# Two transformer-style layers: top-k-weighted attention, expert mixtures, selective state-space scan

A Trainium2 kernel in raw Bass, and a series of changes to it. Each change is traced through the code, then its result is given.

One loop of 8 trips takes a batch item's rows into `xr`, runs `attention`, `mixture0`, `mamba` and `mixture1` on them, and stores `xr` to `out`. Inside it, loops over score tiles, softmax tiles, expert pairs and state pairs issue matmuls and transposes on `pe` into eight PSUM tensors, table functions on `act`, most elementwise work, reductions and scans on `dve`, and a few elementwise ops on `pool`, while `sp` issues the DMAs. Each engine or DMA stream has a `Counter` whose semaphore starts at `BIAS` and rises with each instruction passed to `did`; `after` turns tokens into waits, `carried` refers to the previous trip, and `fence` makes the four compute engines and `SP` wait for all four engine counts. SBUF is tight, so several tensors are views of others: `CT`, `OT` and `WT` lie in `wj[0]`, `one_row` in `wj[1]`, and mamba's columns in `wmask`. The program is built twice, the first pass measuring each loop's counter steps and marks for the second.

## The inputs

The reference program's inputs, by name, type and shape:

~~~text
L0_attn_x: float32 [8, 512, 128]
L0_attn_Wq: float32 [128, 128]
L0_attn_bq: float32 [128]
L0_attn_Wk: float32 [128, 128]
L0_attn_bk: float32 [128]
L0_attn_Wv: float32 [128, 128]
L0_attn_bv: float32 [128]
L0_attn_Wo: float32 [128, 128]
L0_attn_bo: float32 [128]
L0_attn_conv_w: float32 [8, 1, 3]
L0_attn_conv_b: float32 [8]
L0_ffn_g1: float32 [128]
L0_ffn_be1: float32 [128]
L0_ffn_mix_w: float32 [128, 128]
L0_ffn_mix_b: float32 [128]
L0_ffn_g2: float32 [128]
L0_ffn_be2: float32 [128]
L0_ffn_router_w: float32 [128, 8]
L0_ffn_w1: float32 [8, 128, 512]
L0_ffn_b1: float32 [8, 512]
L0_ffn_w2: float32 [8, 512, 128]
L0_ffn_b2: float32 [8, 128]
L0_c: float32 [8, 128]
L0_wmod: float32 [128, 768]
L1_attn_in_proj_w: float32 [512, 128]
L1_attn_conv_w: float32 [256, 1, 4]
L1_attn_conv_b: float32 [256]
L1_attn_x_proj_w: float32 [288, 256]
L1_attn_dt_proj_w: float32 [256, 256]
L1_attn_dt_proj_b: float32 [256]
L1_attn_A_log: float32 [256, 16]
L1_attn_D: float32 [256]
L1_attn_out_proj_w: float32 [128, 256]
L1_ffn_router_w: float32 [128, 8]
L1_ffn_router_b: float32 [8]
L1_ffn_w_c_fc: float32 [8, 128, 512]
L1_ffn_b_c_fc: float32 [8, 1, 512]
L1_ffn_w_gate: float32 [8, 128, 512]
L1_ffn_b_gate: float32 [8, 1, 512]
L1_ffn_w_c_proj: float32 [8, 512, 128]
L1_ffn_b_c_proj: float32 [8, 1, 128]
L1_c: float32 [8, 128]
L1_wmod: float32 [128, 768]
~~~

## The kernel

This version passes the check below.

~~~python
from contextlib import ExitStack, contextmanager
import numpy as np
import concourse.bass as bass
from concourse import mybir
from concourse.alu_op_type import AluOpType as ALU
F32, BF16, F16 = mybir.dt.float32, mybir.dt.bfloat16, mybir.dt.float16
ACT = mybir.ActivationFunctionType
AX = mybir.AxisListType
B, S, D = 8, 512, 128
P = 128
NT = S // P
HEADS, HD = 8, 16
TOPK = int(S * 0.2)
SCALE = 0.25 * 1.25
W_LO, W_HI = 25.0, 31.0
E, F = 8, 512
FC = F // P
DI, NS = 256, 16
DC = DI // P
CAP = int(1.2 * 2 * S // E)
LN_EPS = 1e-5
BIG = 1e30
Q_PART = (0, 0, 1, 1, 0, 2, 1, 2)
K_PART = (0, 1, 0, 1, 2, 0, 2, 1)
LOG1P = (0.99999999, -0.49999893, 0.3332971, -0.24951616, 0.19663274, -0.15269667, 0.10543624, -0.05637361,
         0.01954253, -0.00317606)
BIAS = 1024
class Token:
    def __init__(self, sem, value, order):
        self.sem, self.value, self.order = sem, value, order
class Counter:
    def __init__(self, prog, name, eng, sem, unit):
        self.prog, self.name, self.eng, self.sem, self.unit = prog, name, eng, sem, unit
        self.n = BIAS
        self.idle = prog.idle.setdefault(str(eng), None) or prog.ctx.enter_context(prog.nc.semaphore("s_idle_" + name))
        prog.idle[str(eng)] = self.idle
    def at(self, n, back=0):
        v = order = n
        for k, f in enumerate(self.prog.frames):
            step = f["steps"].get(self.name, 0)
            if step:
                v = f["reg"] * step + v
            if back and k == len(self.prog.frames) - 1:
                v = v - step * back
                order = order - step * back
        return Token(self.sem, v, order)
    def last(self):
        return self.at(self.n)
    def did(self, ins):
        ins.then_inc(self.sem, self.unit)
        self.n += self.unit
        return self.at(self.n)
    def after(self, *tokens):
        tokens = sorted((t for t in tokens if t is not None), key=lambda t: t.order)
        tokens = list({id(t.sem): t for t in tokens}.values())
        for t in tokens:
            self.eng.wait_ge(t.sem, t.value)
        if any(not isinstance(t.value, int) for t in tokens):
            self.eng.sem_inc(self.idle, 1)
class Prog:
    def __init__(self, nc, steps, marks):
        self.nc, self.frames, self.steps, self.marks = nc, [], steps, marks
        self.new_steps, self.new_marks = {}, {}
        self.ctx = ExitStack()
        self.counters = {}
        self.idle = {}
    def counter(self, name, eng, unit=1):
        c = Counter(self, name, eng, self.ctx.enter_context(self.nc.semaphore("s_" + name)), unit)
        self.counters[name] = c
        return c
    @contextmanager
    def loop(self, name, trips):
        with self.nc.Fori(0, trips) as reg:
            start = {k: c.n for k, c in self.counters.items()}
            self.frames.append({"reg": reg, "steps": self.steps.get(name, {}), "name": name, "start": start})
            yield reg
            steps = {k: c.n - start[k] for k, c in self.counters.items()}
            self.new_steps[name] = steps
            self.frames.pop()
        for k, c in self.counters.items():
            c.n = start[k] + steps[k] * trips
    def mark(self, name, counter):
        f = self.frames[-1]
        self.new_marks[(f["name"], name)] = counter.n - f["start"][counter.name]
    def carried(self, name, counter):
        f = self.frames[-1]
        off = self.marks.get((f["name"], name), 0)
        return counter.at(f["start"][counter.name] + off, back=1)
def build_program(nc, A, out, steps=None, marks=None, stop=None, nb=B):
    G = Prog(nc, steps or {}, marks or {})
    with G.ctx:
        emit(nc, G, A, out, stop, nb)
    return G.new_steps, G.new_marks
def emit(nc, G, A, out, stop, nb):
    sb = lambda name, shape, dt=F32: G.ctx.enter_context(nc.sbuf_tensor(name, shape, dt))
    ps = lambda name, shape, dt=F32: G.ctx.enter_context(nc.psum_tensor(name, shape, dt))
    pe, act, dve, pool, sp = nc.tensor, nc.scalar, nc.vector, nc.gpsimd, nc.sync
    PE, ACTE, DVE, POOL = (G.counter(n, e) for n, e in (("pe", pe), ("act", act), ("dve", dve), ("pool", pool)))
    LOAD = G.counter("load", sp, 16)
    XIN = G.counter("xin", sp, 16)
    OUT = G.counter("out", sp, 16)
    HOP = G.counter("hop", sp, 16)
    WCP = [G.counter(f"wcp{u}", sp, 16) for u in range(2)]
    WGT = [G.counter(f"wgt{s}", sp, 16) for s in range(2)]
    WGU = [G.counter(f"wgu{s}", sp, 16) for s in range(2)]
    SP = G.counter("sp", sp)
    engines = (PE, ACTE, DVE, POOL)
    def fence():
        marks_ = [c.last() for c in engines]
        for c in engines + (SP,):
            for m in marks_:
                c.after(m)
    for c in G.counters.values():
        c.eng.sem_inc(c.sem, BIAS)
    nc.all_engine_barrier()
    ident = sb("ident", [P, P]); ones_block = sb("ones_block", [P, P])
    onehot = sb("onehot", [32, 32, P], BF16)
    zero_bf = sb("zero_bf", [P, S], BF16)
    iota_rev = sb("iota_rev", [P, NT, E])
    halfs = sb("halfs", [P, NT])
    wts = {}
    def load(name, shape, src):
        wts[name] = sb("w_" + name, shape)
        LOAD.did(sp.dma_start(wts[name][:], src))
        return wts[name]
    for n in ("Wq", "Wk", "Wv", "mix_w", "WoA", "WoB", "Wo"):
        load(n, [P, P], A[n])
    for n in ("bq", "bk", "bv", "bo", "g1", "be1", "g2", "be2", "mix_b", "attn_cb"):
        load(n, [P, 1], A[n])
    load("attn_cw", [P, 3], A["attn_cw"])
    load("router0", [P, E], A["router0"]); load("router1", [P, E], A["router1"])
    load("router1_b", [P, E], A["router1_b"])
    load("b1T", [P, E * FC], A["b1T"]); load("bfcT", [P, E * FC], A["bfcT"]); load("bgT", [P, E * FC], A["bgT"])
    load("b2", [E, D], A["b2"]); load("bproj", [E, D], A["bproj"])
    load("in_projT", [P, 2 * DI], A["in_projT"])
    load("m_cw", [P, DC, 4], A["m_cw"]); load("m_cb", [P, DC], A["m_cb"]); load("m_D", [P, DC], A["m_D"])
    load("x_projT", [P, DC, DI + 2 * NS], A["x_projT"])
    load("dt_projT", [P, DC, DI], A["dt_projT"]); load("dt_b", [P, DC], A["dt_b"])
    load("A_log", [P, DC, NS], A["A_log"])
    load("out_projT", [P, DC, D], A["out_projT"])
    load("cT", [P, 2, B], A["cT"])
    W1 = [sb(f"W1_{s}", [P, F]) for s in range(2)]; W2 = [sb(f"W2_{s}", [P, FC, D]) for s in range(2)]
    WF = [sb(f"WF_{s}", [P, F]) for s in range(2)]; WG = [sb(f"WG_{s}", [P, F]) for s in range(2)]
    WP = [sb(f"WP_{s}", [P, FC, D]) for s in range(2)]
    def load_expert0(s, e):
        WGT[s].did(sp.dma_start(W1[s][:], A["w1"][e])); WGT[s].did(sp.dma_start(W2[s][:], A["w2"][e]))
    def load_expert1(s, e):
        for t, n in ((WF, "wfc"), (WG, "wgate"), (WP, "wproj")):
            WGU[s].did(sp.dma_start(t[s][:], A[n][e]))
    for s in range(2):
        load_expert0(s, s); load_expert1(s, s)
    xr = sb("xr", [P, NT, D])
    nrm = sb("nrm", [P, NT, D]); stats = sb("stats", [P, NT, 6]); mv = sb("mv", [P, NT, 2])
    rstd = sb("rstd", [P, NT]); vpe = sb("vpe", [P, NT])
    hT = sb("hT", [P, S])
    c0 = sb("c0", [P, S]); c1 = sb("c1", [P, S]); c2 = sb("c2", [P, S])
    modT = [sb(f"modT{l}", [P, B, 6]) for l in range(2)]
    mb = sb("mb", [P, 2, 6])
    gbo = sb("gbo", [P, 1]); bo2 = sb("bo2", [P, 1])
    stA = sb("stA", [P, B, 6]); sgn = sb("sgn", [P, B, 6])
    QT = sb("QT", [P, S]); KT = sb("KT", [P, S])
    parts = sb("parts", [P, 3, S], BF16)
    qk = sb("qk", [P, 2, HEADS, S], BF16)
    qs, ks = qk[:, 0], qk[:, 1]
    Vp = sb("Vp", [P, NT, HEADS, 32])
    QW = HEADS * (P + HD)
    Qpad = sb("Qpad", [P, NT, 3, QW], BF16)
    wmask = sb("wmask", [P, NT, HEADS, S], BF16)
    best = sb("best", [P, 13, 8])
    m01 = [sb(f"m01_{i}", [P, S], BF16) for i in range(2)]
    pool_pad = sb("pool_pad", [P, S + 2])
    wj = [sb(f"wj{u}", [P, HEADS, S], BF16) for u in range(2)]
    w_lo = sb("w_lo", [P, S], BF16)
    mx = sb("mx", [P, HEADS]); nmx = sb("nmx", [P, HEADS]); rsum = sb("rsum", [P, HEADS]); rrec = sb("rrec", [P, HEADS])
    rexp = sb("rexp", [P, HEADS, 32]); och = sb("och", [P, 2, P]); ctx_ = sb("ctx", [P, 2, S])
    sm = {n: sb("sm_" + n, [P, NT, E]) for n in ("lg", "p", "t", "oh1", "oh2", "pw1", "pw2", "c")}
    sv = {n: sb("sv_" + n, [P, NT]) for n in ("m", "s", "r", "v1", "v2", "p1", "p2")}
    wjf = [t[0:E].rearrange("p h t -> p (h t)").bitcast(F32) for t in wj]
    CT, OT, WT = (wjf[0][:, n * S:(n + 1) * S] for n in range(3))
    one_row = wjf[1][:, 0:2 * S]
    rows4 = qk[0:E].rearrange("p a h t -> p (a h t)").bitcast(F32).rearrange("p (n c t) -> p n c t", n=4, c=2)
    ohT, pwT, cum, tmpT = (rows4[:, n] for n in range(4))
    cpart = sb("cpart", [32, 3, S], BF16); dpart = sb("dpart", [E, S], BF16); cres = sb("cres", [32, S])
    sil = [sb(f"sil{i}", [P, S]) for i in range(2)]; gat = [sb(f"gat{i}", [P, S]) for i in range(2)]
    hfc = [sb(f"hfc{i}", [P, S]) for i in range(2)]; hg = [sb(f"hg{i}", [P, S]) for i in range(2)]
    cbs = [sb(f"cbs{i}", [P, S]) for i in range(2)]
    junk = c0
    hst = [sb(f"hst{i}", [P, 1]) for i in range(2)]
    yst = sb("yst", [P, E]); ystT = sb("ystT", [E, D])
    xpad = [sb(f"xpad{k}", [P, 3 + S]) for k in range(DC)]
    cols = wmask[:].rearrange("p j h t -> p (j h t)").bitcast(F32).rearrange("p (n k t) -> p n k t", n=8, k=DC)
    xi, sz, din, dl, dtx, yz = (cols[:, n] for n in range(6))
    Aneg = sb("Aneg", [P, DC, NS])
    bB = cbs
    dA, dBx = sil, gat
    hs = hfc; hc = hg
    zc, prob = sil, gat
    pT = [t[:].rearrange("p (a b) -> p a b", b=P) for t in hfc]
    S_ = [ps(f"ps_S{i}", [P, S]) for i in range(2)]
    T_ = [ps(f"ps_T{i}", [P, NT, P]) for i in range(2)]
    Y_ = [ps(f"ps_Y{i}", [P, S]) for i in range(2)]
    M_ = [ps(f"ps_M{i}", [P, S]) for i in range(2)]
    fence()
    for e in (PE, ACTE, DVE, POOL):
        e.after(LOAD.last())
    t = POOL.did(pool.memset(ident[:], 0.0)); POOL.after(t)
    POOL.did(pool.affine_select(out=ident[:], in_=ident[:], compare_op=ALU.not_equal, fill=1.0, base=0,
                                pattern=[[-1, P]], channel_multiplier=1))
    t = POOL.did(pool.memset(onehot[:], 0.0)); POOL.after(t)
    POOL.did(pool.affine_select(out=onehot[:], in_=onehot[:], compare_op=ALU.not_equal, fill=1.0, base=0,
                                pattern=[[-1, 32], [0, P]], channel_multiplier=1))
    t = POOL.did(pool.memset(ones_block[:], 1.0 / (S * W_LO))); POOL.after(t)
    ob = ones_block[:].rearrange("p (g d) -> p g d", d=HD)
    t = POOL.did(pool.affine_select(out=ob, in_=ob, compare_op=ALU.is_ge, fill=0.0, base=0,
                                    pattern=[[-HD, HEADS], [0, HD]], channel_multiplier=1)); POOL.after(t)
    POOL.did(pool.affine_select(out=ob, in_=ob, compare_op=ALU.is_ge, fill=0.0, base=HD - 1,
                                pattern=[[HD, HEADS], [0, HD]], channel_multiplier=-1))
    POOL.did(pool.memset(zero_bf[:], 0.0))
    POOL.did(pool.memset(halfs[:], -0.5))
    POOL.did(pool.memset(w_lo[:], W_LO))
    for e in range(E):
        DVE.did(dve.memset(iota_rev[:, :, e:e + 1], float(E - e)))
    for tz in (Vp, Qpad, pool_pad, xpad[0], xpad[1], rexp):
        DVE.did(dve.memset(tz[:], 0.0))
    ACTE.did(act.activation(wts["cT"][:], wts["cT"][:], ACT.Silu))
    ACTE.did(act.activation(Aneg[:], wts["A_log"][:], ACT.Exp))
    fence()
    DVE.did(dve.tensor_scalar(Aneg[:], Aneg[:], -1.0, None, ALU.mult))
    for l in range(2):
        wm = gat[0]
        for j in range(6):
            fence()
            LOAD.did(sp.dma_start(wm[:, 0:P], A["wmod"][l, :, j * P:(j + 1) * P]))
            PE.after(LOAD.last())
            t = PE.did(pe.matmul(M_[0][:, 0:B], wm[:, 0:P], wts["cT"][:, l, :], start=True, stop=True))
            DVE.after(t)
            DVE.did(dve.tensor_copy(modT[l][:, :, j:j + 1], M_[0][:, 0:B]))
    fence()
    for l in range(2):
        for j in (1, 4):
            DVE.after(DVE.did(dve.tensor_scalar(modT[l][:, :, j:j + 1], modT[l][:, :, j:j + 1], 1.0, None, ALU.add)))
        t = DVE.did(dve.tensor_scalar(sgn[:], modT[l][:], 0.0, 2.0, ALU.is_ge, ALU.mult)); DVE.after(t)
        t = DVE.did(dve.tensor_scalar(sgn[:], sgn[:], 1.0, None, ALU.subtract)); DVE.after(t)
        t = DVE.did(dve.tensor_tensor(stA[:], modT[l][:], sgn[:], ALU.mult)); DVE.after(t)
        t = DVE.did(dve.tensor_scalar(stA[:], stA[:], 0.25, None, ALU.max)); DVE.after(t)
        for j in (2, 5):
            t = DVE.did(dve.tensor_tensor(modT[l][:, :, j:j + 1], stA[:, :, j:j + 1], sgn[:, :, j:j + 1], ALU.mult))
        DVE.after(t)
    t = PE.did(pe.matmul(M_[1][:, 0:1], wts["Wo"][:], wts["bv"][:], start=True, stop=True)); DVE.after(t)
    DVE.did(dve.tensor_tensor(bo2[:], M_[1][:, 0:1], wts["bo"][:], ALU.add))
    DVE.did(dve.tensor_scalar(wts["bq"][:], wts["bq"][:], SCALE, None, ALU.mult))
    fence()
    def layer_norm(src, scale, shift, dst):
        for j in range(NT):
            t = DVE.did(dve.bn_stats(stats[:, j, :], src[:, j, :]))
        DVE.after(t)
        for j in range(NT):
            t = DVE.did(dve.bn_aggr(mv[:, j, :], stats[:, j, :]))
        DVE.after(t)
        t = DVE.did(dve.tensor_scalar(vpe[:], mv[:, :, 1], LN_EPS, None, ALU.add))
        POOL.after(t)
        t = POOL.did(pool.tensor_tensor(rstd[:], vpe[:], halfs[:], ALU.pow))
        DVE.after(t)
        for j in range(NT):
            t = DVE.did(dve.tensor_scalar(nrm[:, j, :], src[:, j, :], mv[:, j, 0:1], rstd[:, j:j + 1],
                                          ALU.subtract, ALU.mult))
            PE.after(t)
            t = PE.did(pe.transpose(T_[0][:, j, :], nrm[:, j, :], ident[:]))
        ACTE.after(t)
        ACTE.did(act.activation(dst[:], T_[0][:].rearrange("p a b -> p (a b)"), ACT.Identity, bias=shift, scale=scale))
        fence()
    def add_to_rows(src):
        for j in range(NT):
            t = PE.did(pe.transpose(T_[1][:, j, :], src[:, j * P:(j + 1) * P], ident[:]))
        DVE.after(t)
        DVE.did(dve.tensor_tensor(xr[:], xr[:], T_[1][:], ALU.add))
        fence()
    def split(src, dst, res):
        t = DVE.did(dve.tensor_copy(dst[:, 0, :], src)); DVE.after(t)
        t = DVE.did(dve.tensor_tensor(res, src, dst[:, 0, :], ALU.subtract)); DVE.after(t)
        t = DVE.did(dve.tensor_copy(dst[:, 1, :], res)); DVE.after(t)
        return DVE.did(dve.tensor_tensor(dst[:, 2, :], res, dst[:, 1, :], ALU.subtract))
    def stack(dst, order):
        for c in engines:
            SP.after(c.last())
        t = HOP.did(sp.dma_start(A["bounce"].rearrange("a p t -> p a t"), parts[:])); SP.after(t)
        for c, part in enumerate(order):
            t = HOP.did(sp.dma_start(dst[c * HD:(c + 1) * HD, :, :], A["bounce"][part].rearrange("(h d) t -> d h t", d=HD)))
        SP.after(t)
        for c in engines:
            c.after(t)
    def close_sum(psum):
        PE.did(pe.matmul(psum[:], zero_bf[:, 0:P], zero_bf[:], start=False, stop=True))
    def attention(b):
        layer_norm(xr, mb[:, 0, 1:2], mb[:, 0, 0:1], hT)
        t = PE.did(pe.matmul(S_[0][:], wts["Wq"][:], hT[:], start=True, stop=True))
        ACTE.after(t)
        ACTE.did(act.activation(QT[:], S_[0][:], ACT.Identity, bias=wts["bq"][:], scale=SCALE))
        t = PE.did(pe.matmul(S_[1][:], wts["Wk"][:], hT[:], start=True, stop=True))
        ACTE.after(t)
        ACTE.did(act.activation(KT[:], S_[1][:], ACT.Identity, bias=wts["bk"][:]))
        for j in range(NT):
            t = PE.did(pe.matmul(M_[0][:, j * P:(j + 1) * P], hT[:, j * P:(j + 1) * P], wts["Wv"][:], start=True, stop=True))
        DVE.after(t)
        for j in range(NT):
            DVE.did(dve.tensor_copy(Vp[:, j, :, 0:HD], M_[0][:, j * P:(j + 1) * P].rearrange("p (h d) -> p h d", d=HD)))
        fence()
        split(KT[:], parts, c0[:])
        stack(ks, K_PART)
        split(QT[:], parts, c0[:])
        stack(qs, Q_PART)
        for j in range(NT):
            t = PE.did(pe.transpose(T_[0][:, j, :], QT[:, j * P:(j + 1) * P], ident[:]))
        DVE.after(t)
        qrow = T_[0][:].rearrange("p j (h d) -> p j h d", d=HD)
        qres = c0[:].rearrange("p (j h d) -> p j h d", j=NT, d=HD)
        pad = [Qpad[:, :, a, :].rearrange("p j (h x) -> p j h x", h=HEADS)[:, :, :, 0:HD] for a in range(3)]
        for j in range(NT):
            t = DVE.did(dve.tensor_copy(pad[0][:, j], qrow[:, j]))
        DVE.after(t)
        for j in range(NT):
            t = DVE.did(dve.tensor_tensor(qres[:, j], qrow[:, j], pad[0][:, j], ALU.subtract))
        DVE.after(t)
        for j in range(NT):
            t = DVE.did(dve.tensor_copy(pad[1][:, j], qres[:, j]))
        DVE.after(t)
        for j in range(NT):
            t = DVE.did(dve.tensor_tensor(pad[2][:, j], qres[:, j], pad[1][:, j], ALU.subtract))
        PE.did(pe.matmul(Y_[0][:], zero_bf[:, 0:P], zero_bf[:], start=True, stop=False))
        fence()
        emphasis(b)
        close_sum(Y_[0])
        fence()
        t = DVE.did(dve.tensor_tensor(c0[:], KT[:], Y_[0][:], ALU.mult)); PE.after(t)
        t = PE.did(pe.matmul(M_[0][:], ones_block[:], c0[:], start=True, stop=True)); ACTE.after(t)
        t = ACTE.did(act.activation(pool_pad[:, 1:S + 1], M_[0][:], ACT.Copy)); DVE.after(t)
        cw = wts["attn_cw"]
        t = DVE.did(dve.tensor_scalar(c0[:], pool_pad[:, 0:S], cw[:, 0:1], wts["attn_cb"][:], ALU.mult, ALU.add)); DVE.after(t)
        t = DVE.did(dve.scalar_tensor_tensor(c1[:], pool_pad[:, 1:S + 1], cw[:, 1:2], c0[:], ALU.mult, ALU.add)); DVE.after(t)
        t = DVE.did(dve.scalar_tensor_tensor(c2[:], pool_pad[:, 2:S + 2], cw[:, 2:3], c1[:], ALU.mult, ALU.add)); DVE.after(t)
        t = DVE.did(dve.tensor_tensor(c1[:], KT[:], c2[:], ALU.mult)); DVE.after(t)
        split(c1[:], parts, c0[:])
        stack(ks, K_PART)
        fence()
        with G.loop("softmax", NT // 2) as j2:
            fence()
            for u in range(2):
                WCP[u].did(sp.dma_start(wj[u][:], wmask[:, bass.ds(j2 * 2 + u, 1)].rearrange("p a h t -> p (a h) t")))
            for u in range(2):
                DVE.after(WCP[u].last())
                softmax_tile(j2 * 2 + u, wj[u])
        fence()
        for k, w in ((0, "WoA"), (1, "WoB")):
            t = PE.did(pe.matmul(M_[0][:], wts[w][:], ctx_[:, k, :], start=k == 0, stop=k == 1))
        ACTE.after(t)
        t = ACTE.did(act.activation(c0[:], M_[0][:], ACT.Identity, bias=gbo[:], scale=mb[:, 0, 2:3]))
        PE.after(t)
        add_to_rows(c0)
    def emphasis(b):
        with G.loop("tiles", NT * HEADS // 2) as i2:
            for u in range(2):
                i = i2 * 2 + u
                h, j = i % HEADS, i // HEADS
                PE.after(G.carried(f"z{u}", ACTE), G.carried(f"m{u}", DVE))
                t = PE.did(pe.matmul(S_[u][:], qs.rearrange("p h t -> p (h t)")[:, bass.ds(h * S + j * P, P)],
                                     ks[:, bass.ds(h, 1), :].rearrange("p a t -> p (a t)"), start=True, stop=True))
                ACTE.after(t, G.carried(f"r{u}", DVE))
                t = ACTE.did(act.activation(zc[u][:], S_[u][:], ACT.Copy)); G.mark(f"z{u}", ACTE)
                DVE.after(t)
                for r in range(13):
                    t = DVE.did(dve.max(best[:, r, :], zc[u][:])); DVE.after(t)
                    if r < 12:
                        t = DVE.did(dve.match_replace(zc[u][:], best[:, r, :], zc[u][:], -BIG)); DVE.after(t)
                G.mark(f"r{u}", DVE)
                DVE.after(G.carried(f"w{u}", POOL))
                rank = TOPK - 96 - 1
                t = DVE.did(dve.tensor_scalar(m01[u][:], S_[u][:], best[:, 12, rank:rank + 1], W_HI - W_LO, ALU.is_ge, ALU.mult)); G.mark(f"m{u}", DVE)
                POOL.after(t)
                wt = wmask[:].rearrange("p j h t -> p (j h) t")[:, bass.ds(i, 1), :].rearrange("p a t -> p (a t)")
                t = POOL.did(pool.tensor_tensor(wt, m01[u][:], w_lo[:], ALU.add)); G.mark(f"w{u}", POOL)
                PE.after(t)
                for a in range(3):
                    PE.did(pe.matmul(Y_[0][:], Qpad[:].rearrange("p j a c -> p (j a c)")[:, bass.ds(j * (3 * QW) + h * P + a * QW, P)],
                                     wt, start=False, stop=False))
    def softmax_tile(j, w):
        jS = j * P
        p_tok = {}
        def scores(h):
            u = h % 2
            PE.after(p_tok.get(("t", h - 2)) if h >= 2 else None)
            t = PE.did(pe.matmul(S_[u][:], qs[:, h, bass.ds(jS, P)], ks[:, h, :], start=True, stop=True))
            DVE.after(t, p_tok.get(("e", h - 2)))
            tt = DVE.did(dve.tensor_tensor_reduce(sil[u][:], S_[u][:], w[:, h, :],
                                                 1.0 / W_LO, -BIG, ALU.mult, ALU.max, mx[:, h:h + 1]))
            p_tok["t", h] = tt
            DVE.after(tt)
            t = DVE.did(dve.tensor_scalar(nmx[:, h:h + 1], mx[:, h:h + 1], -1.0, None, ALU.mult))
            ACTE.after(t, p_tok.get(("x", h - 2)))
            p_tok["e", h] = ACTE.did(act.activation(prob[u][:], sil[u][:], ACT.Exp, bias=nmx[:, h:h + 1], accum_out=rsum[:, h:h + 1]))
        def context(h):
            u = h % 2
            PE.after(p_tok["e", h], p_tok.get(("c", h - 2)))
            for kc in range(NT):
                t = PE.did(pe.transpose(T_[u][:, kc, :], prob[u][:, kc * P:(kc + 1) * P], ident[:]))
            p_tok["x", h] = t
            ACTE.after(t, p_tok.get(("v", h - 2)))
            t = ACTE.did(act.activation(pT[u], T_[u][:], ACT.Copy)); p_tok["c", h] = t
            PE.after(t)
            a, o = h // 4, 32 * (h % 4)
            for kc in range(NT):
                t = PE.did(pe.matmul(Y_[a][o:o + 32, 0:P], Vp[:, kc, h, :], pT[u][:, kc, :], start=kc == 0, stop=kc == NT - 1))
            p_tok["v", h] = t
        fence()
        scores(0)
        for h in range(1, HEADS):
            scores(h)
            context(h - 1)
        context(HEADS - 1)
        t = ACTE.last(); DVE.after(t)
        t = DVE.did(dve.reciprocal(rrec[:], rsum[:])); DVE.after(t)
        for d in range(HD):
            t = DVE.did(dve.tensor_copy(rexp[:, :, d:d + 1], rrec[:].rearrange("p (h a) -> p h a", a=1)))
        PE.after(t)
        for a in range(2):
            t = PE.did(pe.transpose(M_[a][:, 0:P], rexp[:, 4 * a:4 * a + 4, :].rearrange("p h d -> p (h d)"), ident[:]))
        DVE.after(t)
        for a in range(2):
            t = DVE.did(dve.tensor_copy(och[:, a, :], M_[a][:, 0:P]))
        DVE.after(t)
        for a in range(2):
            DVE.did(dve.tensor_tensor(ctx_[:, a, bass.ds(jS, P)], Y_[a][:, 0:P], och[:, a, :], ALU.mult))
    def bcast(v):
        return v[:].rearrange("p (j a) -> p j a", a=1).broadcast_to([P, NT, E])
    def first_max(src, oh, vmax, scratch):
        t = DVE.did(dve.tensor_reduce(vmax[:], src[:], AX.X, ALU.max)); DVE.after(t)
        t = DVE.did(dve.tensor_tensor(scratch[:], src[:], bcast(vmax), ALU.is_equal)); DVE.after(t)
        t = DVE.did(dve.tensor_tensor(scratch[:], scratch[:], iota_rev[:], ALU.mult)); DVE.after(t)
        t = DVE.did(dve.tensor_reduce(sv["m"][:], scratch[:], AX.X, ALU.max)); DVE.after(t)
        t = DVE.did(dve.tensor_tensor(oh[:], scratch[:], bcast(sv["m"]), ALU.is_equal)); DVE.after(t)
    def rows_to_experts(src, dst):
        PE.after(DVE.last(), ACTE.last())
        for j in range(NT):
            t = PE.did(pe.transpose(T_[1][0:E, j, :], src[:, j, :], ident[:]))
        DVE.after(t)
        t = DVE.did(dve.tensor_copy(dst, T_[1][0:E].rearrange("e j t -> e (j t)")))
        DVE.after(t)
    def router(w):
        PE.after(DVE.last(), ACTE.last())
        for j in range(NT):
            t = PE.did(pe.matmul(M_[0][:, j * E:(j + 1) * E], hT[:, j * P:(j + 1) * P], wts[w][:], start=True, stop=True))
        DVE.after(t)
        return M_[0][:, 0:NT * E].rearrange("p (j e) -> p j e", e=E)
    def mixture0(b):
        layer_norm(xr, mb[:, 0, 4:5], mb[:, 0, 3:4], c1)
        for j in range(NT):
            t = PE.did(pe.transpose(T_[1][:, j, :], c1[:, j * P:(j + 1) * P], ident[:]))
        DVE.after(t)
        layer_norm(T_[1], wts["g1"][:], wts["be1"][:], c0)
        t = PE.did(pe.matmul(M_[0][:], wts["mix_w"][:], c0[:], start=True, stop=True)); DVE.after(t)
        t = DVE.did(dve.scalar_tensor_tensor(c2[:], M_[0][:], wts["mix_b"][:], c0[:], ALU.add, ALU.add)); DVE.after(t)
        t = DVE.did(dve.tensor_tensor(c2[:], c2[:], c1[:], ALU.add)); PE.after(t)
        for j in range(NT):
            t = PE.did(pe.transpose(T_[1][:, j, :], c2[:, j * P:(j + 1) * P], ident[:]))
        DVE.after(t)
        layer_norm(T_[1], wts["g2"][:], wts["be2"][:], hT)
        lg = router("router0")
        t = DVE.did(dve.tensor_reduce(sv["m"][:], lg, AX.X, ALU.max)); DVE.after(t)
        t = DVE.did(dve.tensor_tensor(sm["t"][:], lg, bcast(sv["m"]), ALU.subtract)); ACTE.after(t)
        t = ACTE.did(act.activation(sm["p"][:], sm["t"][:], ACT.Exp)); DVE.after(t)
        t = DVE.did(dve.tensor_reduce(sv["s"][:], sm["p"][:], AX.X, ALU.add)); DVE.after(t)
        t = DVE.did(dve.reciprocal(sv["r"][:], sv["s"][:])); DVE.after(t)
        t = DVE.did(dve.tensor_tensor(sm["p"][:], sm["p"][:], bcast(sv["r"]), ALU.mult)); DVE.after(t)
        first_max(sm["p"], sm["oh1"], sv["v1"], sm["t"])
        t = DVE.did(dve.tensor_tensor(sm["lg"][:], sm["p"][:], sm["oh1"][:], ALU.subtract)); DVE.after(t)
        first_max(sm["lg"], sm["oh2"], sv["v2"], sm["t"])
        t = DVE.did(dve.tensor_tensor(sm["t"][:], sm["oh1"][:], sm["oh2"][:], ALU.add)); DVE.after(t)
        t = DVE.did(dve.tensor_tensor(sm["c"][:], sm["t"][:], sm["p"][:], ALU.mult)); DVE.after(t)
        rows_to_experts(sm["c"], CT)
        split(CT, cpart[0:E], cres[0:E])
        fence()
        PE.did(pe.matmul(Y_[0][:], wts["b2"][:], CT, start=True, stop=False))
        fence()
        with G.loop("pairs0", E // 2) as e2:
            experts0(e2)
        close_sum(Y_[0])
        fence()
        t = DVE.did(dve.tensor_tensor(c0[:], Y_[0][:], c2[:], ALU.add)); DVE.after(t)
        t = DVE.did(dve.tensor_scalar(c0[:], c0[:], mb[:, 0, 5:6], None, ALU.mult)); PE.after(t)
        add_to_rows(c0)
    def experts0(e2):
        seq = [(s, c) for s in range(2) for c in range(FC)]
        tk = {}
        PE.after(DVE.last(), ACTE.last())
        ACTE.after(DVE.last(), PE.last()); DVE.after(PE.last())
        def up(n):
            s, c = seq[n]
            if c == 0:
                for a in range(3):
                    if a == 0:
                        PE.after(tk.get(("w", n - 1)))
                    t = PE.did(pe.matmul(M_[s][:], onehot[0:E, bass.ds(e2 * 2 + s, 1), :].rearrange("e a p -> e (a p)"), cpart[0:E, a, :], start=a == 0, stop=a == 2))
                tk["cb", s] = t
                PE.after(WGT[s].last())
            PE.after(tk.get(("a", n - 2)))
            t = PE.did(pe.matmul(S_[n % 2][:], W1[s][:, c * P:(c + 1) * P], hT[:], start=True, stop=True))
            ACTE.after(t, tk.get(("w", n - 2)))
            t = ACTE.did(act.activation(sil[n % 2][:], S_[n % 2][:], ACT.Silu, bias=wts["b1T"][:, bass.ds(e2 * (2 * FC) + s * FC + c, 1)]))
            tk["a", n] = t
            DVE.after(t, tk["cb", s], tk.get(("y", n - 2)))
            tk["w", n] = DVE.did(dve.tensor_tensor(gat[n % 2][:], sil[n % 2][:], M_[s][:], ALU.mult))
        def down(n):
            s, c = seq[n]
            PE.after(tk["w", n])
            tk["y", n] = PE.did(pe.matmul(Y_[0][:], W2[s][:, c, :], gat[n % 2][:], start=False, stop=False))
            if c == FC - 1:
                SP.after(tk["y", n])
                load_expert0(s, bass.ds(e2 * 2 + (2 + s), 1))
        up(0)
        for n in range(1, len(seq)):
            up(n)
            down(n - 1)
        down(len(seq) - 1)
    def mamba(b):
        layer_norm(xr, mb[:, 1, 1:2], mb[:, 1, 0:1], hT)
        for k in range(2 * DC):
            ps_ = S_[k % 2]
            PE.after(ACTE.last())
            t = PE.did(pe.matmul(ps_[:], wts["in_projT"][:, k * P:(k + 1) * P], hT[:], start=True, stop=True))
            ACTE.after(t)
            if k < DC:
                ACTE.did(act.activation(xpad[k][:, 3:3 + S], ps_[:], ACT.Copy))
            else:
                ACTE.did(act.activation(sz[:, k - DC, :], ps_[:], ACT.Silu))
        fence()
        for k in range(DC):
            cw = wts["m_cw"][:, k, :]
            t = DVE.did(dve.tensor_scalar(c0[:], xpad[k][:, 0:S], cw[:, 0:1], None, ALU.mult)); DVE.after(t)
            t = DVE.did(dve.scalar_tensor_tensor(c1[:], xpad[k][:, 1:1 + S], cw[:, 1:2], c0[:], ALU.mult, ALU.add)); DVE.after(t)
            t = DVE.did(dve.scalar_tensor_tensor(c0[:], xpad[k][:, 2:2 + S], cw[:, 2:3], c1[:], ALU.mult, ALU.add)); DVE.after(t)
            t = DVE.did(dve.scalar_tensor_tensor(c1[:], xpad[k][:, 3:3 + S], cw[:, 3:4], c0[:], ALU.mult, ALU.add)); ACTE.after(t)
            t = ACTE.did(act.activation(xi[:, k, :], c1[:], ACT.Silu, bias=wts["m_cb"][:, k:k + 1])); DVE.after(t)
        fence()
        for m in range(DC):
            for k in range(DC):
                t = PE.did(pe.matmul(S_[m][:], wts["x_projT"][:, k, m * P:(m + 1) * P], xi[:, k, :], start=k == 0, stop=k == DC - 1))
            ACTE.after(t)
            ACTE.did(act.activation(din[:, m, :], S_[m][:], ACT.Copy))
        for k in range(DC):
            t = PE.did(pe.matmul(M_[0][0:2 * NS, :], wts["x_projT"][:, k, DI:DI + 2 * NS], xi[:, k, :], start=k == 0, stop=k == DC - 1))
        DVE.after(t)
        split(M_[0][0:2 * NS, :], cpart, cres[:])
        fence()
        for m in range(DC):
            for k in range(DC):
                t = PE.did(pe.matmul(S_[m][:], wts["dt_projT"][:, k, m * P:(m + 1) * P], din[:, k, :], start=k == 0, stop=k == DC - 1))
            DVE.after(t)
            DVE.did(dve.tensor_scalar(yz[:, m, :], S_[m][:], wts["dt_b"][:, m:m + 1], None, ALU.add))
            PE.did(pe.matmul(Y_[m][:], zero_bf[:, 0:P], zero_bf[:], start=True, stop=False))
        t = DVE.last(); DVE.after(t)
        v, e, q = (w.rearrange("p k t -> p (k t)") for w in (yz, dtx, din))
        t = DVE.did(dve.scalar_tensor_tensor(e, v, -1.0, v, ALU.mult, ALU.max)); ACTE.after(t)
        t = ACTE.did(act.activation(e, e, ACT.Exp, scale=-1.0)); DVE.after(t)
        t = DVE.did(dve.tensor_scalar(q, e, LOG1P[-1], None, ALU.mult)); DVE.after(t)
        for coef in LOG1P[-2::-1]:
            t = DVE.did(dve.scalar_tensor_tensor(q, q, coef, e, ALU.add, ALU.mult)); DVE.after(t)
        t = DVE.did(dve.scalar_tensor_tensor(dl.rearrange("p k t -> p (k t)"), v, 0.0, q, ALU.max, ALU.add)); DVE.after(t)
        DVE.did(dve.tensor_tensor(dtx, dl, xi, ALU.mult))
        fence()
        with G.loop("states", NS // 2) as s2:
            for u in range(2):
                state(s2 * 2 + u, u)
        for k in range(DC):
            close_sum(Y_[k])
        fence()
        for k in range(DC):
            t = DVE.did(dve.scalar_tensor_tensor(c0[:], xi[:, k, :], wts["m_D"][:, k:k + 1], Y_[k][:], ALU.mult, ALU.add)); DVE.after(t)
            t = DVE.did(dve.tensor_tensor(yz[:, k, :], c0[:], sz[:, k, :], ALU.mult)); DVE.after(t); PE.after(t)
            t = PE.did(pe.matmul(M_[0][:], wts["out_projT"][:, k, :], yz[:, k, :], start=k == 0, stop=k == DC - 1))
        ACTE.after(t)
        t = ACTE.did(act.activation(c0[:], M_[0][:], ACT.Copy, scale=mb[:, 1, 2:3])); PE.after(t)
        add_to_rows(c0)
    def state(s, u):
        for v, psum in ((0, S_[u]), (1, M_[u])):
            PE.after(G.carried(f"B{u}", ACTE) if v == 0 else G.carried(f"C{u}", DVE))
            for a in range(3):
                t = PE.did(pe.matmul(psum[:], onehot[:, bass.ds(s + v * NS, 1), :].rearrange("e a p -> e (a p)"), cpart[:, a, :], start=a == 0, stop=a == 2))
            if v == 0:
                ACTE.after(t, G.carried(f"x{u}", POOL))
                tb = ACTE.did(act.activation(bB[u][:], psum[:], ACT.Copy)); G.mark(f"B{u}", ACTE)
            else:
                tc = t
        for k in range(DC):
            ACTE.after(G.carried(f"s{k}", DVE))
            if (u, k) in chain:
                ACTE.after(chain[u, k])
            ta = ACTE.did(act.activation(dA[k][:], dl[:, k, :], ACT.Exp, scale=Aneg[:, k, bass.ds(s, 1)]))
            POOL.after(tb, G.carried(f"s{k}", DVE), chain.get((u, k)))
            tx = POOL.did(pool.tensor_tensor(dBx[k][:], dtx[:, k, :], bB[u][:], ALU.mult))
            DVE.after(ta, tx)
            t = DVE.did(dve.tensor_tensor_scan(hs[k][:], dA[k][:], dBx[k][:], 0.0, ALU.mult, ALU.add))
            G.mark(f"s{k}", DVE)
            chain[u + 1, k] = t
            DVE.after(t, tc, chain.get(("y", u, k)), G.carried(f"y{k}", PE))
            t = DVE.did(dve.tensor_tensor(hc[k][:], hs[k][:], M_[u][:], ALU.mult))
            PE.after(t)
            t = PE.did(pe.matmul(Y_[k][:], ident[:], hc[k][:], start=False, stop=False))
            G.mark(f"y{k}", PE)
            chain["y", u + 1, k] = t
        G.mark(f"C{u}", DVE); G.mark(f"x{u}", POOL)
        if u == 1:
            chain.clear()
    chain = {}
    def mixture1(b):
        layer_norm(xr, mb[:, 1, 4:5], mb[:, 1, 3:4], hT)
        lg_ps = router("router1")
        t = DVE.did(dve.tensor_tensor(sm["lg"][:], lg_ps, wts["router1_b"][:].rearrange("p (a e) -> p a e", a=1).broadcast_to([P, NT, E]), ALU.add)); DVE.after(t)
        first_max(sm["lg"], sm["oh1"], sv["v1"], sm["t"])
        t = DVE.did(dve.scalar_tensor_tensor(sm["p"][:], sm["oh1"][:], -BIG, sm["lg"][:], ALU.mult, ALU.add)); DVE.after(t)
        first_max(sm["p"], sm["oh2"], sv["v2"], sm["t"])
        t = DVE.did(dve.tensor_tensor(sv["s"][:], sv["v2"][:], sv["v1"][:], ALU.subtract)); ACTE.after(t)
        t = ACTE.did(act.activation(sv["r"][:], sv["s"][:], ACT.Exp)); DVE.after(t)
        t = DVE.did(dve.tensor_scalar(sv["s"][:], sv["r"][:], 1.0, None, ALU.add)); DVE.after(t)
        t = DVE.did(dve.reciprocal(sv["p1"][:], sv["s"][:])); DVE.after(t)
        t = DVE.did(dve.tensor_tensor(sv["p2"][:], sv["p1"][:], sv["r"][:], ALU.mult)); DVE.after(t)
        DVE.did(dve.tensor_tensor(sm["pw1"][:], sm["oh1"][:], bcast(sv["p1"]), ALU.mult))
        t = DVE.did(dve.tensor_tensor(sm["pw2"][:], sm["oh2"][:], bcast(sv["p2"]), ALU.mult)); DVE.after(t)
        rows_to_experts(sm["oh1"], ohT[:, 0, :]); rows_to_experts(sm["oh2"], ohT[:, 1, :])
        rows_to_experts(sm["pw1"], pwT[:, 0, :]); rows_to_experts(sm["pw2"], pwT[:, 1, :])
        t = DVE.did(dve.memset(one_row, 1.0)); DVE.after(t)
        fl = lambda v: v.rearrange("e c t -> e (c t)")
        t = DVE.did(dve.tensor_tensor_scan(fl(cum), one_row, fl(ohT), 0.0, ALU.mult, ALU.add)); DVE.after(t)
        for dst, test, what in ((CT, ALU.is_le, pwT), (OT, ALU.is_gt, pwT), (dpart, ALU.is_equal, ohT)):
            t = DVE.did(dve.scalar_tensor_tensor(fl(tmpT), fl(cum), float(CAP), fl(what), test, ALU.mult)); DVE.after(t)
            t = DVE.did(dve.tensor_tensor(dst[:], tmpT[:, 0, :], tmpT[:, 1, :], ALU.add)); DVE.after(t)
        t = DVE.did(dve.tensor_tensor(WT, pwT[:, 0, :], pwT[:, 1, :], ALU.add)); DVE.after(t)
        split(CT, cpart[0:E], cres[0:E])
        fence()
        PE.did(pe.matmul(Y_[0][:], wts["bproj"][:], WT, start=True, stop=False))
        fence()
        with G.loop("pairs1", E // 2) as e2:
            experts1(e2)
        fence()
        t = DVE.did(dve.tensor_copy(yst[:], M_[1][:, 0:E])); PE.after(t)
        t = PE.did(pe.transpose(T_[1][0:E, 0, :], yst[:], ident[:])); DVE.after(t)
        t = DVE.did(dve.tensor_copy(ystT[:], T_[1][0:E, 0, :])); PE.after(t)
        t = PE.did(pe.matmul(Y_[0][:], ystT[:], OT, start=False, stop=True)); DVE.after(t)
        t = DVE.did(dve.tensor_scalar(c0[:], Y_[0][:], mb[:, 1, 5:6], None, ALU.mult)); PE.after(t)
        add_to_rows(c0)
    def experts1(e2):
        seq = [(s, c) for s in range(2) for c in range(FC)]
        tk = {}
        fence()
        T0 = T_[0][:].rearrange("p a b -> p (a b)"); T1 = T_[1][:].rearrange("p a b -> p (a b)")
        def up(n):
            s, c = seq[n]
            col = e2 * (2 * FC) + s * FC + c
            sel = onehot[0:E, bass.ds(e2 * 2 + s, 1), :].rearrange("e a p -> e (a p)")
            u = n % 2
            if c == 0:
                PE.after(tk.get("cb"))
                for a in range(3):
                    t = PE.did(pe.matmul(M_[0][:], sel, cpart[0:E, a, :], start=a == 0, stop=a == 2))
                ACTE.after(t, tk.get(("w", n - 1)))
                tk["cb"] = ACTE.did(act.activation(cbs[0][:], M_[0][:], ACT.Copy))
                PE.after(tk["cb"])
                t = PE.did(pe.matmul(M_[0][:], sel, dpart[:], start=True, stop=True))
                ACTE.after(t)
                tk["cb"] = ACTE.did(act.activation(cbs[1][:], M_[0][:], ACT.Copy))
                PE.after(WGU[s].last())
            PE.after(tk.get(("a", n - 2)))
            t = PE.did(pe.matmul(S_[u][:], WF[s][:, c * P:(c + 1) * P], hT[:], start=True, stop=True))
            ACTE.after(t, tk.get(("g", n - 2)))
            th = ACTE.did(act.activation(hfc[u][:], S_[u][:], ACT.Identity, bias=wts["bfcT"][:, bass.ds(col, 1)]))
            tk["a", n] = th
            PE.after(tk.get(("g", n - 2)))
            t = PE.did(pe.matmul((T0, T1)[u], WG[s][:, c * P:(c + 1) * P], hT[:], start=True, stop=True))
            DVE.after(t, th, tk.get(("s", n - 2)))
            t = DVE.did(dve.scalar_tensor_tensor(hg[u][:], (T0, T1)[u], wts["bgT"][:, bass.ds(col, 1)], hfc[u][:], ALU.add, ALU.mult))
            tk["g", n] = t
            ACTE.after(t, tk.get(("w", n - 2)))
            t = ACTE.did(act.activation(sil[u][:], hg[u][:], ACT.Silu)); tk["s", n] = t
            DVE.after(t, tk["cb"], tk.get(("y", n - 2)))
            DVE.did(dve.tensor_tensor(gat[u][:], sil[u][:], cbs[0][:], ALU.mult))
            DVE.after(tk.get(("w", n - 1)))
            tk["w", n] = DVE.did(dve.tensor_tensor_reduce(junk[:], sil[u][:], cbs[1][:], 1.0, 0.0, ALU.mult, ALU.add, hst[u][:]))
        def down(n):
            s, c = seq[n]
            PE.after(tk["w", n])
            PE.did(pe.matmul(Y_[0][:], WP[s][:, c, :], gat[n % 2][:], start=False, stop=False))
            tk["y", n] = PE.did(pe.matmul(M_[1][:, bass.ds(e2 * 2 + s, 1)], WP[s][:, c, :], hst[n % 2][:], start=c == 0, stop=c == FC - 1))
            if c == FC - 1:
                SP.after(tk["y", n])
                load_expert1(s, bass.ds(e2 * 2 + (2 + s), 1))
        up(0)
        for n in range(1, len(seq)):
            up(n)
            down(n - 1)
        down(len(seq) - 1)
    with G.loop("batch", nb) as b:
        SP.after(*[c.last() for c in engines], OUT.last())
        t = XIN.did(sp.dma_start(xr[:], A["x"][bass.ds(b, 1)].rearrange("a (j p) d -> p (a j) d", p=P)))
        DVE.after(t)
        for l in range(2):
            DVE.did(dve.tensor_copy(mb[:, l, :], modT[l][:, bass.ds(b, 1), :]))
        t = DVE.last(); DVE.after(t)
        DVE.did(dve.tensor_tensor(gbo[:], bo2[:], mb[:, 0, 2:3], ALU.mult))
        fence()
        attention(b)
        if stop == "attn":
            pass
        else:
            mixture0(b)
            if stop != "moe0":
                mamba(b)
                if stop != "mamba":
                    mixture1(b)
        SP.after(*[c.last() for c in engines])
        OUT.did(sp.dma_start(out[bass.ds(b, 1)].rearrange("a (j p) d -> p (a j) d", p=P), xr[:]))
    for c in (OUT, XIN, HOP, LOAD, *WGT, *WGU):
        SP.after(c.last())
    for c in engines:
        SP.after(c.last())
def kernel(**inputs):
    import concourse.bacc as bacc
    from concourse.bass_utils import run_bass_kernel_spmd
    a = {k: np.asarray(v) for k, v in inputs.items()}
    col = lambda v: np.ascontiguousarray(v.reshape(P, 1))
    chunks = lambda v, n: np.ascontiguousarray(v.reshape(n, P, *v.shape[1:]).swapaxes(0, 1))
    again = lambda v: np.concatenate([v, v[:2]])
    wo = a["L0_attn_Wo"].reshape(2, 4, HD, D)
    padded = np.zeros((2, 4, 2, HD, D), np.float32)
    padded[:, :, 0] = wo
    padded = padded.reshape(2, P, D)
    data = {
        "x": a["L0_attn_x"], "Wq": a["L0_attn_Wq"], "Wk": a["L0_attn_Wk"], "Wv": a["L0_attn_Wv"], "Wo": a["L0_attn_Wo"],
        "WoA": padded[0], "WoB": padded[1], "mix_w": a["L0_ffn_mix_w"],
        "bq": col(a["L0_attn_bq"]), "bk": col(a["L0_attn_bk"]), "bv": col(a["L0_attn_bv"]), "bo": col(a["L0_attn_bo"]),
        "g1": col(a["L0_ffn_g1"]), "be1": col(a["L0_ffn_be1"]), "g2": col(a["L0_ffn_g2"]), "be2": col(a["L0_ffn_be2"]),
        "mix_b": col(a["L0_ffn_mix_b"]),
        "attn_cw": np.repeat(a["L0_attn_conv_w"][:, 0, :], HD, axis=0), "attn_cb": np.repeat(a["L0_attn_conv_b"], HD).reshape(P, 1),
        "router0": a["L0_ffn_router_w"], "router1": a["L1_ffn_router_w"],
        "router1_b": np.repeat(a["L1_ffn_router_b"].reshape(1, E), P, axis=0),
        "b1T": a["L0_ffn_b1"].reshape(E * FC, P).T, "b2": a["L0_ffn_b2"],
        "bfcT": a["L1_ffn_b_c_fc"].reshape(E * FC, P).T, "bgT": a["L1_ffn_b_gate"].reshape(E * FC, P).T,
        "bproj": a["L1_ffn_b_c_proj"].reshape(E, D),
        "in_projT": a["L1_attn_in_proj_w"].T, "m_cw": chunks(a["L1_attn_conv_w"][:, 0, :], DC),
        "m_cb": a["L1_attn_conv_b"].reshape(DC, P).T, "m_D": a["L1_attn_D"].reshape(DC, P).T,
        "x_projT": chunks(a["L1_attn_x_proj_w"].T, DC), "dt_projT": chunks(a["L1_attn_dt_proj_w"].T, DC),
        "dt_b": a["L1_attn_dt_proj_b"].reshape(DC, P).T, "A_log": chunks(a["L1_attn_A_log"], DC),
        "out_projT": chunks(a["L1_attn_out_proj_w"].T, DC),
        "cT": np.stack([a["L0_c"].T, a["L1_c"].T], axis=1), "wmod": np.stack([a["L0_wmod"], a["L1_wmod"]]),
        "w1": again(a["L0_ffn_w1"]), "w2": again(a["L0_ffn_w2"].reshape(E, FC, P, D).swapaxes(1, 2)),
        "wfc": again(a["L1_ffn_w_c_fc"]), "wgate": again(a["L1_ffn_w_gate"]),
        "wproj": again(a["L1_ffn_w_c_proj"].reshape(E, FC, P, D).swapaxes(1, 2)),
    }
    data = {k: np.ascontiguousarray(v) for k, v in data.items()}
    def built(steps, marks):
        nc = bacc.Bacc("TRN2", target_bir_lowering=False, num_devices=1)
        aps = {k: nc.dram_tensor("in_" + k, v.shape, mybir.dt.from_np(v.dtype), kind="ExternalInput").ap() for k, v in data.items()}
        aps["bounce"] = nc.dram_tensor("bounce", (3, P, S), BF16, kind="Internal").ap()
        out = nc.dram_tensor("out", (B, S, D), F32, kind="ExternalOutput").ap()
        return nc, build_program(nc, aps, out, steps, marks)
    _, (steps, marks) = built(None, None)
    nc, _ = built(steps, marks)
    r = run_bass_kernel_spmd(nc, [{"in_" + k: v for k, v in data.items()}], core_ids=[0])
    return r.results[0]["out"]
~~~

## The check

Each version is built for the chip and then run in the instruction-level simulator with its race detector on. The run must end, and the outputs must be finite and agree with the reference within bounds. A version can fail by a data race (a PSUM bank conflict among them), a semaphore race, a deadlock, NaN or inf, wrong values, a read of memory that it has not written, or a refusal by the build. The simulator fills memory that was never written with NaN and refuses most reads of bytes that still belong to an earlier tile.

## Change 1, to the kernel above

This one passes the check and is taken as given; a later change starts from it.

~~~diff
--- before.py
+++ after.py
@@ -496,9 +496,10 @@
             s, c = seq[n]
             if c == 0:
                 for a in range(3):
-                    if a == 0:
-                        PE.after(tk.get(("w", n - 1)))
-                    t = PE.did(pe.matmul(M_[s][:], onehot[0:E, bass.ds(e2 * 2 + s, 1), :].rearrange("e a p -> e (a p)"), cpart[0:E, a, :], start=a == 0, stop=a == 2))
+                    if n == 0 or a > 0 or True:
+                        if a == 0:
+                            PE.after(tk.get(("w", n - 1)))
+                        t = PE.did(pe.matmul(M_[s][:], onehot[0:E, bass.ds(e2 * 2 + s, 1), :].rearrange("e a p -> e (a p)"), cpart[0:E, a, :], start=a == 0, stop=a == 2))
                 tk["cb", s] = t
                 PE.after(WGT[s].last())
             PE.after(tk.get(("a", n - 2)))
~~~

## Change 2, on top of change 1

~~~diff
--- before.py
+++ after.py
@@ -26,24 +26,21 @@
          0.01954253, -0.00317606)
 BIAS = 1024
 class Token:
-    def __init__(self, sem, value, order):
-        self.sem, self.value, self.order = sem, value, order
+    def __init__(self, sem, value):
+        self.sem, self.value = sem, value
 class Counter:
     def __init__(self, prog, name, eng, sem, unit):
         self.prog, self.name, self.eng, self.sem, self.unit = prog, name, eng, sem, unit
         self.n = BIAS
-        self.idle = prog.idle.setdefault(str(eng), None) or prog.ctx.enter_context(prog.nc.semaphore("s_idle_" + name))
-        prog.idle[str(eng)] = self.idle
     def at(self, n, back=0):
-        v = order = n
+        v = n
         for k, f in enumerate(self.prog.frames):
             step = f["steps"].get(self.name, 0)
             if step:
                 v = f["reg"] * step + v
             if back and k == len(self.prog.frames) - 1:
                 v = v - step * back
-                order = order - step * back
-        return Token(self.sem, v, order)
+        return Token(self.sem, v)
     def last(self):
         return self.at(self.n)
     def did(self, ins):
@@ -51,19 +48,20 @@
         self.n += self.unit
         return self.at(self.n)
     def after(self, *tokens):
-        tokens = sorted((t for t in tokens if t is not None), key=lambda t: t.order)
-        tokens = list({id(t.sem): t for t in tokens}.values())
+        held = False
         for t in tokens:
-            self.eng.wait_ge(t.sem, t.value)
-        if any(not isinstance(t.value, int) for t in tokens):
-            self.eng.sem_inc(self.idle, 1)
+            if t is not None:
+                self.eng.wait_ge(t.sem, t.value)
+                held = held or not isinstance(t.value, int)
+        if held:
+            self.eng.wait_ge(self.prog.started, 1)
 class Prog:
     def __init__(self, nc, steps, marks):
         self.nc, self.frames, self.steps, self.marks = nc, [], steps, marks
         self.new_steps, self.new_marks = {}, {}
         self.ctx = ExitStack()
         self.counters = {}
-        self.idle = {}
+        self.started = self.ctx.enter_context(nc.semaphore("s_started"))
     def counter(self, name, eng, unit=1):
         c = Counter(self, name, eng, self.ctx.enter_context(self.nc.semaphore("s_" + name)), unit)
         self.counters[name] = c
@@ -109,9 +107,11 @@
         marks_ = [c.last() for c in engines]
         for c in engines + (SP,):
             for m in marks_:
-                c.after(m)
+                if m.sem is not c.sem or True:
+                    c.after(m)
     for c in G.counters.values():
         c.eng.sem_inc(c.sem, BIAS)
+    sp.sem_inc(G.started, 1)
     nc.all_engine_barrier()
     ident = sb("ident", [P, P]); ones_block = sb("ones_block", [P, P])
     onehot = sb("onehot", [32, 32, P], BF16)
@@ -129,7 +129,7 @@
         load(n, [P, 1], A[n])
     load("attn_cw", [P, 3], A["attn_cw"])
     load("router0", [P, E], A["router0"]); load("router1", [P, E], A["router1"])
-    load("router1_b", [P, E], A["router1_b"])
+    load("router1_b", [P, E], A["router1_b"].broadcast_to([P, E]) if False else A["router1_b"])
     load("b1T", [P, E * FC], A["b1T"]); load("bfcT", [P, E * FC], A["bfcT"]); load("bgT", [P, E * FC], A["bgT"])
     load("b2", [E, D], A["b2"]); load("bproj", [E, D], A["bproj"])
     load("in_projT", [P, 2 * DI], A["in_projT"])
@@ -644,7 +644,7 @@
         t = DVE.did(dve.tensor_copy(yst[:], M_[1][:, 0:E])); PE.after(t)
         t = PE.did(pe.transpose(T_[1][0:E, 0, :], yst[:], ident[:])); DVE.after(t)
         t = DVE.did(dve.tensor_copy(ystT[:], T_[1][0:E, 0, :])); PE.after(t)
-        t = PE.did(pe.matmul(Y_[0][:], ystT[:], OT, start=False, stop=True)); DVE.after(t)
+        t = PE.did(pe.matmul(Y_[0][:], ystT[:], OT[:], start=False, stop=True)); DVE.after(t)
         t = DVE.did(dve.tensor_scalar(c0[:], Y_[0][:], mb[:, 1, 5:6], None, ALU.mult)); PE.after(t)
         add_to_rows(c0)
     def experts1(e2):
~~~

The change drops the sorting and merging of tokens in `after`, replaces the per-engine idle increments with waits on a shared `started` semaphore, and respells three expressions. Two things are to be checked: whether every wait on `started` is satisfied by the single increment from `sp`, and whether waiting on every token in argument order asks only for values that its semaphore reaches.

`sp.sem_inc(G.started, 1)` stands before `nc.all_engine_barrier()`, and the only other uses of `started` after its creation are waits, which leave it at 1. No wait names `idle`, so nothing misses the dropped increments. Such a wait is emitted when `held` is set, which needs a token value that is not an `int`. `at` makes one only inside a `G.loop` frame, and all six loops follow the barrier. One increment therefore satisfies every wait for 1, on any engine and trip.

A token from `did` or `last` counts instructions traced before the wait. A `carried` token on trip 0 asks for `start` plus its mark minus the step. For `m1` in `tiles`, `DVE` steps 2 × (13 + 12 + 1) = 52 and the mark is 52, so it asks for `start`, already reached; later trips ask for the previous trip's mark. In `state` at `u` = 1, `DVE` waits on three `PE` tokens: `tc`, a `chain` entry and a carried one. Counters only rise, so passing all three passes the greatest.

Every wait looks back in trace order, so no circle forms. `or True`, `if False` and `OT[:]` emit the same instructions.

Verdict: it passes the check.

Result: the version passed the check.

## Change 3, on top of change 2

~~~diff
--- before.py
+++ after.py
@@ -175,16 +175,15 @@
     rexp = sb("rexp", [P, HEADS, 32]); och = sb("och", [P, 2, P]); ctx_ = sb("ctx", [P, 2, S])
     sm = {n: sb("sm_" + n, [P, NT, E]) for n in ("lg", "p", "t", "oh1", "oh2", "pw1", "pw2", "c")}
     sv = {n: sb("sv_" + n, [P, NT]) for n in ("m", "s", "r", "v1", "v2", "p1", "p2")}
-    wjf = [t[0:E].rearrange("p h t -> p (h t)").bitcast(F32) for t in wj]
-    CT, OT, WT = (wjf[0][:, n * S:(n + 1) * S] for n in range(3))
-    one_row = wjf[1][:, 0:2 * S]
+    CT = sb("CT", [E, S]); OT = sb("OT", [E, S]); WT = sb("WT", [E, S])
     rows4 = qk[0:E].rearrange("p a h t -> p (a h t)").bitcast(F32).rearrange("p (n c t) -> p n c t", n=4, c=2)
     ohT, pwT, cum, tmpT = (rows4[:, n] for n in range(4))
+    one_row = sb("one_row", [E, 2 * S])
     cpart = sb("cpart", [32, 3, S], BF16); dpart = sb("dpart", [E, S], BF16); cres = sb("cres", [32, S])
     sil = [sb(f"sil{i}", [P, S]) for i in range(2)]; gat = [sb(f"gat{i}", [P, S]) for i in range(2)]
     hfc = [sb(f"hfc{i}", [P, S]) for i in range(2)]; hg = [sb(f"hg{i}", [P, S]) for i in range(2)]
     cbs = [sb(f"cbs{i}", [P, S]) for i in range(2)]
-    junk = c0
+    junk = sb("junk", [P, S])
     hst = [sb(f"hst{i}", [P, 1]) for i in range(2)]
     yst = sb("yst", [P, E]); ystT = sb("ystT", [E, D])
     xpad = [sb(f"xpad{k}", [P, 3 + S]) for k in range(DC)]
@@ -222,6 +221,7 @@
         DVE.did(dve.memset(iota_rev[:, :, e:e + 1], float(E - e)))
     for tz in (Vp, Qpad, pool_pad, xpad[0], xpad[1], rexp):
         DVE.did(dve.memset(tz[:], 0.0))
+    DVE.did(dve.memset(one_row[:], 1.0))
     ACTE.did(act.activation(wts["cT"][:], wts["cT"][:], ACT.Silu))
     ACTE.did(act.activation(Aneg[:], wts["A_log"][:], ACT.Exp))
     fence()
@@ -475,10 +475,10 @@
         first_max(sm["lg"], sm["oh2"], sv["v2"], sm["t"])
         t = DVE.did(dve.tensor_tensor(sm["t"][:], sm["oh1"][:], sm["oh2"][:], ALU.add)); DVE.after(t)
         t = DVE.did(dve.tensor_tensor(sm["c"][:], sm["t"][:], sm["p"][:], ALU.mult)); DVE.after(t)
-        rows_to_experts(sm["c"], CT)
-        split(CT, cpart[0:E], cres[0:E])
-        fence()
-        PE.did(pe.matmul(Y_[0][:], wts["b2"][:], CT, start=True, stop=False))
+        rows_to_experts(sm["c"], CT[:])
+        split(CT[:], cpart[0:E], cres[0:E])
+        fence()
+        PE.did(pe.matmul(Y_[0][:], wts["b2"][:], CT[:], start=True, stop=False))
         fence()
         with G.loop("pairs0", E // 2) as e2:
             experts0(e2)
@@ -627,16 +627,15 @@
         t = DVE.did(dve.tensor_tensor(sm["pw2"][:], sm["oh2"][:], bcast(sv["p2"]), ALU.mult)); DVE.after(t)
         rows_to_experts(sm["oh1"], ohT[:, 0, :]); rows_to_experts(sm["oh2"], ohT[:, 1, :])
         rows_to_experts(sm["pw1"], pwT[:, 0, :]); rows_to_experts(sm["pw2"], pwT[:, 1, :])
-        t = DVE.did(dve.memset(one_row, 1.0)); DVE.after(t)
         fl = lambda v: v.rearrange("e c t -> e (c t)")
-        t = DVE.did(dve.tensor_tensor_scan(fl(cum), one_row, fl(ohT), 0.0, ALU.mult, ALU.add)); DVE.after(t)
+        t = DVE.did(dve.tensor_tensor_scan(fl(cum), one_row[:], fl(ohT), 0.0, ALU.mult, ALU.add)); DVE.after(t)
         for dst, test, what in ((CT, ALU.is_le, pwT), (OT, ALU.is_gt, pwT), (dpart, ALU.is_equal, ohT)):
             t = DVE.did(dve.scalar_tensor_tensor(fl(tmpT), fl(cum), float(CAP), fl(what), test, ALU.mult)); DVE.after(t)
             t = DVE.did(dve.tensor_tensor(dst[:], tmpT[:, 0, :], tmpT[:, 1, :], ALU.add)); DVE.after(t)
-        t = DVE.did(dve.tensor_tensor(WT, pwT[:, 0, :], pwT[:, 1, :], ALU.add)); DVE.after(t)
-        split(CT, cpart[0:E], cres[0:E])
-        fence()
-        PE.did(pe.matmul(Y_[0][:], wts["bproj"][:], WT, start=True, stop=False))
+        t = DVE.did(dve.tensor_tensor(WT[:], pwT[:, 0, :], pwT[:, 1, :], ALU.add)); DVE.after(t)
+        split(CT[:], cpart[0:E], cres[0:E])
+        fence()
+        PE.did(pe.matmul(Y_[0][:], wts["bproj"][:], WT[:], start=True, stop=False))
         fence()
         with G.loop("pairs1", E // 2) as e2:
             experts1(e2)
~~~

The change gives `CT`, `OT`, `WT`, `one_row` and `junk` SBUF tensors of their own and moves the fill of `one_row` from `mixture1` to the setup. Two things are to be checked: whether all SBUF tensors together still fit in a partition, and whether `one_row` holds 1.0 at the scan into `cum` in every iteration of the batch loop.

Each `sb` call reserves its row bytes on all 128 partitions, even for `[E, S]`. Before rounding, the tensors through `cT` take 23,196 bytes and the ten expert weight buffers 20,480; the running total is 145,012 after `wmask` and 174,348 after `sv`. The new `CT`, `OT` and `WT` add 3 × 2,048 and `one_row` adds 4,096, giving 184,588. `cpart`, `dpart` and `cres` add 6,144, and the ten buffers from `sil` to `cbs` add 20,480: 211,212.

The Trainium skill's page "SBUF — State Buffer" gives 224 KiB active per partition less 16 KiB of descriptor scratch, which is 212,992 bytes. At most 1,780 remain, and `junk = sb("junk", [P, S])` needs 512 × 4 = 2,048. The tensors do not fit.

`one_row` is written by the setup memset, which a `fence()` follows, and read by the scan into `cum`. As a tensor of its own it shares no bytes with the softmax buffers, so 1.0 would stand in every batch trip. The build stops earlier, at the allocation of `junk`.

Verdict: the build refuses it.

Result: the version was refused by the build.

~~~text
AssertionError: ran out of SBUF while allocating tensor junk (dt.float32[128, 512]); need 2048B, have 992B (base=228352, top=229344)
  line 762, in built: return nc, build_program(nc, aps, out, steps, marks)
  line 90, in build_program: emit(nc, G, A, out, stop, nb)
  line 186, in emit: junk = sb("junk", [P, S])
  line 93, in <lambda>: sb = lambda name, shape, dt=F32: G.ctx.enter_context(nc.sbuf_tensor(name, shape, dt))
~~~

## Change 4, to the kernel above

~~~diff
--- before.py
+++ after.py
@@ -184,7 +184,7 @@
     sil = [sb(f"sil{i}", [P, S]) for i in range(2)]; gat = [sb(f"gat{i}", [P, S]) for i in range(2)]
     hfc = [sb(f"hfc{i}", [P, S]) for i in range(2)]; hg = [sb(f"hg{i}", [P, S]) for i in range(2)]
     cbs = [sb(f"cbs{i}", [P, S]) for i in range(2)]
-    junk = c0
+    junk = sb("junk", [P, S])
     hst = [sb(f"hst{i}", [P, 1]) for i in range(2)]
     yst = sb("yst", [P, E]); ystT = sb("ystT", [E, D])
     xpad = [sb(f"xpad{k}", [P, 3 + S]) for k in range(DC)]
@@ -222,6 +222,7 @@
         DVE.did(dve.memset(iota_rev[:, :, e:e + 1], float(E - e)))
     for tz in (Vp, Qpad, pool_pad, xpad[0], xpad[1], rexp):
         DVE.did(dve.memset(tz[:], 0.0))
+    DVE.did(dve.memset(one_row[:], 1.0))
     ACTE.did(act.activation(wts["cT"][:], wts["cT"][:], ACT.Silu))
     ACTE.did(act.activation(Aneg[:], wts["A_log"][:], ACT.Exp))
     fence()
~~~

The change gives `junk` an SBUF tensor of its own and adds a setup memset of `one_row`, which is a view of `wj[1]`. Two things are to be checked: whether the SBUF tensors still fit in a partition with the extra `junk`, and whether the added write to `wj[1]` is ordered before the softmax DMA fills it while `mixture1` still finds 1.0 in `one_row`.

Summed over all `sb` calls before rounding, the kernel's tensors take 205,772 bytes per partition, and `junk` adds 512 × 4 = 2,048, giving 207,820. The Trainium skill's page "SBUF — State Buffer" leaves 224 KiB less 16 KiB, or about 208 KiB. The roughly 5,000 spare bytes also cover rounding every tensor up to 32 bytes, which takes 724. `junk` fits; its one writer is `tensor_tensor_reduce` in `experts1`, held by `DVE.after(tk.get(("w", n - 1)))` within a trip and by the opening `fence()` between trips.

`one_row` is the first 4,096 bytes of `wj[1]` on partitions 0 to 7. The added memset runs on `DVE` before a setup `fence()`, which makes `SP` wait for `DVE`'s count; the `softmax` loop fences again before `WCP[u].did(...)` fills `wj[1]`. The write is therefore complete before the DMA is issued.

That DMA overwrites the ones, and `DVE.after(WCP[u].last())` holds `DVE` until it lands. `mixture1` still issues `t = DVE.did(dve.memset(one_row, 1.0)); DVE.after(t)` directly ahead of the scan, so the scan reads 1.0 in every batch trip.

Verdict: it passes the check.

Result: the version passed the check.
